# A change to a kernel

A Trainium2 kernel in raw Bass. Each change is traced through the code before it is run; then its result is given, and at the end why.

## The inputs

From the reference program:

~~~python
kernel_name = 'mk_gps_d2_gnn_r32_60f088'
~~~

The reference program's inputs, by name, type and shape:

~~~text
x: float32 [3125, 256]
src: int32 [50000]
dst: int32 [50000]
edge_type_6: int32 [50000]
edge_weight: float32 [50000]
L0_gnn_W: float32 [4, 256, 64]
L0_gnn_bias: float32 [4, 64]
L0_gnn_ln1_g: float32 [4, 64]
L0_gnn_ln1_b: float32 [4, 64]
L0_gnn_ln2_g: float32 [256]
L0_gnn_ln2_b: float32 [256]
L0_mix_Wqkv: float32 [256, 768]
L0_mix_Wout: float32 [256, 256]
L0_mix_gamma: float32 [256]
L0_ffn_Wr: float32 [256, 8]
L0_ffn_br: float32 [8]
L0_ffn_W1: float32 [8, 256, 256]
L0_ffn_b1: float32 [8, 256]
L0_ffn_g1: float32 [8, 256]
L0_ffn_be1: float32 [8, 256]
L0_ffn_m1: float32 [8, 256]
L0_ffn_v1: float32 [8, 256]
L0_ffn_W2: float32 [8, 256, 256]
L0_ffn_b2: float32 [8, 256]
L0_ffn_g2: float32 [8, 256]
L0_ffn_be2: float32 [8, 256]
L0_ffn_m2: float32 [8, 256]
L0_ffn_v2: float32 [8, 256]
L0_ffn_Wo: float32 [8, 256, 256]
L0_ffn_bo: float32 [8, 256]
L1_gnn_W: float32 [6, 256, 256]
L1_gnn_b: float32 [6, 256]
L1_gnn_in_proj_w: float32 [768, 256]
L1_gnn_in_proj_b: float32 [768]
L1_gnn_attn_out_w: float32 [256, 256]
L1_gnn_attn_out_b: float32 [256]
L1_gnn_proj_w: float32 [256, 256]
L1_gnn_proj_b: float32 [256]
L1_mix_ln1_w: float32 [256]
L1_mix_ln1_b: float32 [256]
L1_mix_Wx: float32 [256, 256]
L1_mix_bx: float32 [256]
L1_mix_Wq: float32 [32, 32]
L1_mix_Wk: float32 [32, 32]
L1_mix_Wv: float32 [32, 32]
L1_mix_Wo: float32 [256, 256]
L1_mix_bo: float32 [256]
L1_mix_ln2_w: float32 [256]
L1_mix_ln2_b: float32 [256]
L1_mix_W1: float32 [1024, 256]
L1_mix_b1: float32 [1024]
L1_mix_W2: float32 [256, 1024]
L1_mix_b2: float32 [256]
L1_ffn_router_w: float32 [32, 256]
L1_ffn_router_b: float32 [32]
L1_ffn_W1: float32 [32, 256, 64]
L1_ffn_b1: float32 [32, 64]
L1_ffn_W2: float32 [32, 64, 256]
L1_ffn_b2: float32 [32, 256]
~~~

## The kernel

This version passes the check below. Parts that the changes do not touch are left out, as marked.

~~~python
from contextlib import ExitStack
import numpy as np
import concourse.bass as bass
from concourse import mybir
F32 = mybir.dt.float32
I32 = mybir.dt.int32
U32 = mybir.dt.uint32
ALU = mybir.AluOpType
ACT = mybir.ActivationFunctionType
AX = mybir.AxisListType
NODES = 3125
D = 256
P = 125
TILES = NODES // P
# ... lines 15 to 18 left out
EDGES = 50000
ETILES = EDGES // P
EB = 8
EROWS = 100
EBLK = ETILES // EROWS
REL = 6
# ... lines 25 to 29 left out
EXP = 32
EH = 64
# ... lines 32 to 38 stand in the diff
LOOK = 4
TURNS = ETILES // EB
def gps_two_layers(nc, A, out):
    ctx = ExitStack()
    with ctx:
        def sb(name, shape, dt=F32):
            return ctx.enter_context(nc.sbuf_tensor(name, shape, dt))
        def sem(name):
            return ctx.enter_context(nc.semaphore(name))
        def dram(name, shape, dt=F32):
            return nc.dram_tensor(name, shape, dt, kind="Internal").ap()
        ps = [ctx.enter_context(nc.psum_tensor(f"bank{i}", [128, 512], F32)) for i in range(8)]
# ... lines 51 to 54 left out
        rows = sb("rows", [P, TILES * D])
        ident = sb("ident", [128, 128])
# ... lines 57 to 63 left out
        gather_col = (src0.bitcast(I32), src1.bitcast(I32))
        zeros = sb("zeros", [128, D + 1])
# ... lines 66 to 72 stand in the diff
        class Counted:
            def __init__(self, handle, base):
                self.sem, self.base = handle, base
        counts = {}
        def counted(name, total):
            if name not in counts:
                counts[name] = [sem(name), 0]
            handle, base = counts[name]
            counts[name][1] += total
            return Counted(handle, base)
        class Carver:
            def __init__(self):
                self.at = 0
# ... lines 86 to 90 left out
        phase_done = sem("phase_done")
        engines = 5
        def phase_end(e, n):
            e.drain().then_inc(phase_done, 1)
            e.wait_ge(phase_done, engines * n)
        job_done = sem("job_done")
        def job_end(e, n):
            e.drain().then_inc(job_done, 1)
            e.wait_ge(job_done, 3 * n)
        def weave(e, step, first, turns, pieces):
            with e.Fori(0, turns) as k:
                for u in range(EB):
                    step(e, first + k, u)
                    for piece in pieces.get(u, ()):
                        piece(k)
        paces = {n: sem(f"pace_{n}") for n in ("act", "pool", "dve", "pe")}
        def own(e, name):
            e.sem_inc(paces[name], 1)
        def tiles(e, body, n=2):
            turns = TILES // n
            with e.Fori(0, turns) as k:
                for u in range(n):
                    body(n * k + u, u, k)
            for u in range(TILES % n):
                body(n * turns + u, u, turns)
        def tiles_lagged(e, ahead, behind):
            ahead(0, 0, 0)
            with e.Fori(0, TILES // 2) as k:
                ahead(2 * k + 1, 1, k)
                behind(2 * k, 0, k)
                ahead(2 * k + 2, 0, k + 1)
                behind(2 * k + 1, 1, k)
            behind(TILES - 1, 0, TILES // 2)
        def col(ap, i, n=1):
            return ap[:, bass.ds(i, n)]
        def cm(v):
            return v.rearrange("(c p) n -> p c n", p=128)
        def as3(ap, b):
            return ap.rearrange("p (a b) -> p a b", b=b)
        def over(ap, n):
            return ap.unsqueeze(2).broadcast_to([ap.shape[0], ap.shape[1], n])
        def row_of(v, n, parts=128):
            return v.rearrange("(a n) -> a n", a=1).broadcast_to([parts, n])
# ... lines 134 to 144 left out
        class Norm:
            def __init__(s, src, dst, affine, nb=5, turned=True):
                s.src, s.dst, s.affine, s.nb, s.make_turned = src, dst, affine, nb, turned
                s.stats_ready = counted("ln_stats_ready", 1)
                s.rstd_ready = counted("ln_rstd_ready", 1)
                if turned:
                    s.stage_ready = counted("ln_stage_ready", TILES)
                    s.turned = counted("ln_turned", TILES + nb)
                    s.turned_out = counted("ln_turned_out", TILES + nb)
                c = Carver()
                c.at = NORM_AT
                s.st = c(P, TILES * 6)
                s.a, s.b, s.q, s.mean, s.var, s.rstd = [c(P, TILES) for _ in range(6)]
                s.stage = as3(c(P, nb * D), D)
                c.at += 4 * max(0, affine - 1)
                s.gcol, s.bcol = c(128, 2), c(128, 2)
# ... lines 161 to 174 left out
            def turn(s, e, t, u):
                e.wait_ge(s.stage_ready.sem, s.stage_ready.base + t + 1)
                e.wait_ge(s.turned_out.sem, s.turned_out.base + t + 1)
                e.transpose(ps[u][:, 0:P], s.stage[:, u, 0:128], ident[0:P, 0:P])
                e.transpose(ps[u][:, P:2 * P], s.stage[:, u, 128:256], ident[0:P, 0:P]).then_inc(s.turned.sem, 1)
# ... lines 180 to 203 left out
            def tensor(s, e):
                e.sem_inc(s.turned.sem, s.nb)
                tiles(e, lambda t, u, k: s.turn(e, t, u), s.nb)
# ... lines 207 to 213 left out
            def woven_tensor(s, e, step, first):
                e.sem_inc(s.turned.sem, s.nb)
                weave(e, step, first, TILES // s.nb, {2 * b + 1: [lambda k, b=b: s.turn(e, s.nb * k + b, b)] for b in range(s.nb)})
                s.turn(e, TILES - 1, 0)
            def woven_scalar(s, e, step, first):
                e.sem_inc(s.turned_out.sem, s.nb)
                weave(e, step, first, TILES // s.nb, {2 * b + 1: [lambda k, b=b: s.move(e, s.nb * k + b, b)] for b in range(s.nb)})
# ... lines 221 to 234 stand in the diff
                s.pick = as3(c(P, EB * P), P)
                s.sums = as3(c(P, EB * (D + 1)), D + 1)
                s.same = c(P, P)
                s.junk = c(P, P)
                s.count = c(P, 1)
                s.move = c(P, 1)
                s.gather_index = c(P, EB, I32)
                s.scatter_index = c(P, EB, I32)
                assert c.at <= JOBS_AT
# ... lines 244 to 248 left out
            def sync_turns(s, e, first, last):
                with e.Fori(first, last) as i:
                    for h in range(2):
                        e.wait_ge(s.picked.sem, s.picked.base + (i - 1) * EB + (h + 1) * (EB // 2))
                        s.sync_load(e, i, h)
            def pick_tile(s, e, i, u):
                n = i * EB + u
                if u % (EB // 2) == 0:
                    half = s.keys_loaded[u // (EB // 2)]
                    e.wait_ge(half.sem, half.base + 16 * (i + 1))
# ... lines 259 to 261 left out
                if s.la == 0:
                    e.tensor_scalar(s.pick[:, u, :], keys, col(key_col[0], n), col(weight_col, n),
                                    ALU.is_equal, ALU.mult)
# ... lines 265 to 271 stand in the diff
                e.drain()
                e.tensor_scalar(s.move, s.count, 1.0, col(spare_gap[s.la], n), ALU.min, ALU.mult)
                e.drain()
# ... lines 275 to 281 stand in the diff
                s.pick_tile(e, i + (u + LOOK) // EB, (u + LOOK) % EB)
            def vector_end(s, e):
# ... lines 284 to 295 stand in the diff
                e.indirect_dma_start(out=s.got[:, u, 0:D], out_offset=None, in_=s.table[:, :],
# ... lines 297 to 312 stand in the diff
            def gpsimd_step(s, e, i, u):
                s.scatter(e, i, u)
                s.gather(e, i + (u + LOOK) // EB, (u + LOOK) % EB)
            def gpsimd_end(s, e):
                for u in range(EB):
# ... lines 318 to 325 stand in the diff
                n = i * EB + u
                e.wait_ge(s.picked.sem, s.picked.base + n + 1)
                e.wait_ge(s.gathered[u].sem, s.gathered[u].base + 16 * (i + 1))
                e.wait_ge(s.sums_out.sem, s.sums_out.base + n + 1)
# ... lines 330 to 340 stand in the diff
                s.staged = counted("prj_staged", TILES)
                s.turned = counted("prj_turned", TILES + 2)
                s.moved = counted("prj_moved", TILES + 2)
                s.product = counted("prj_product", TILES + 2)
                s.used = counted("prj_used", TILES + 2)
                s.w = weights
                c = Carver()
                c.at = at
                s.stage = as3(c(P, 2 * D), D)
                s.lt = c(128, 2 * 2 * P).rearrange("p (u c n) -> p u c n", u=2, c=2)
                s.end = c.at
            def gpsimd(s, e, src):
                def fill(t, u, k):
                    e.wait_ge(s.turned.sem, s.turned.base + t + 1)
# ... lines 355 to 361 left out
            def turn(s, e, t, u):
                e.wait_ge(s.staged.sem, s.staged.base + t + 1)
                e.wait_ge(s.moved.sem, s.moved.base + t + 1)
                e.transpose(ps[u][:, 0:P], s.stage[:, u, 0:128], ident[0:P, 0:P])
                e.transpose(ps[u][:, P:2 * P], s.stage[:, u, 128:256], ident[0:P, 0:P]).then_inc(s.turned.sem, 1)
            def multiply(s, e, t, u):
                e.wait_ge(s.moved.sem, s.moved.base + t + 3)
                e.wait_ge(s.used.sem, s.used.base + t + 1)
                for c in range(2):
                    mm = e.matmul(ps[2 + u][0:P, 0:D], s.lt[:, u, c, :], s.w[:, c, :],
                                  start=(c == 0), stop=(c == 1))
                mm.then_inc(s.product.sem, 1)
            def move(s, e, t, u):
# ... lines 375 to 384 stand in the diff
            def out(s, u):
                return ps[2 + u][0:P, 0:D]
            def woven_tensor(s, e, step, first):
                e.sem_inc(s.turned.sem, 2)
# ... lines 389 to 405 left out
        class Attend:
            def __init__(s, at, scale, wqkv, bias, w_out):
# ... lines 408 to 522 left out
            def woven_vector(s, e, step, first, maxed):
# ... lines 524 to 552 left out
                def spread(t, u, k):
# ... lines 554 to 605 left out
        c.at = JOBS_AT
# ... lines 607 to 613 left out
        prj0 = Project(att0.m, att0.end)
        c.at = prj0.end
# ... lines 616 to 638 stand in the diff
            y = rows[:, lo * D:hi * D]
            mean, rs = (over(z[:, lo * heads:hi * heads], w) for z in (g_mean, g_rs))
# ... lines 641 to 664 left out
        gsem = {x: sem(f"gate_{x}") for x in ("lt_ready", "logits", "shifted", "exp")}
# ... lines 666 to 670 left out
        RW = REL * (D + 1)
# ... lines 672 to 681 stand in the diff
        c.at = at
# ... lines 683 to 691 left out
        scores = c(P, REL * REL * HEADS)
# ... lines 693 to 701 stand in the diff
        w_qkv1 = as3(c(128, 2 * 768), 768)
# ... lines 703 to 708 left out
        c.at = prj3.end
# ... lines 710 to 713 left out
        mlp_hidden_at = c.at
# ... lines 715 to 721 stand in the diff
        w_ao = as3(c(128, 2 * D), D)
        w_pr = as3(c(128, 2 * D), D)
        prj1.w, prj2.w = w_ao, w_pr
# ... lines 725 to 729 left out
        c.at = mlp_weights_at
# ... lines 731 to 734 left out
        assert c.at <= att1.m_at
        c.at = mlp_hidden_at
# ... lines 737 to 743 stand in the diff
        b_1 = c(128, 16)
# ... lines 745 to 763 stand in the diff
        ohT = rows[0:EXP, 0:NODES]
# ... lines 765 to 768 left out
        PRJ3_AT = ATT1_AT + TILES // 2
        LN4_AT = PRJ3_AT + TILES // 4
# ... lines 771 to 777 stand in the diff
        @block.sync
        def _(sp):
            sp.dma_start(as3(x_cur[:, :], D), A["x"].rearrange("(t p) d -> p t d", p=P)).then_inc(x_loaded, 16)
            for r, n in enumerate(("src", "dst", "edge_type_6")):
                sp.dma_start(as3(raw_i[r], P), A[n].rearrange("(a q j) -> q a j", q=EROWS, j=P)).then_inc(edge_loaded, 16)
            sp.dma_start(as3(raw_w, P), A["edge_weight"].rearrange("(a q j) -> q a j", q=EROWS, j=P)).then_inc(edge_loaded, 16)
            sp.wait_ge(edge_ready, 1)
            for la, k in enumerate((src_f, key1_f)):
                sp.dma_start(key_row[la].rearrange("(a q j) -> q a j", q=EROWS, j=P), as3(k, P)).then_inc(rows_written, 16)
            sp.wait_ge(rows_written, 32)
            phase_end(sp, 1)
# ... lines 789 to 795 stand in the diff
                msg[0].sync_load(sp, 0, h)
# ... lines 797 to 813 stand in the diff
            sp.dma_start(w_r[:, :, :], cm(A["L0_ffn_Wr"])).then_inc(ffn0_loaded, 16)
# ... lines 815 to 820 stand in the diff
                    sp.wait_ge(we_used, 2 * k + u + 1)
# ... lines 822 to 825 left out
            sp.dma_start(ln[3].gcol, A["mix1_ln1_w"]).then_inc(mix1_loaded, 16)
            sp.dma_start(ln[3].bcol, A["mix1_ln1_b"]).then_inc(mix1_loaded, 16)
            sp.dma_start(ln[4].gcol, A["mix1_ln2_w"]).then_inc(mix1_loaded, 16)
            sp.dma_start(ln[4].bcol, A["mix1_ln2_b"]).then_inc(mix1_loaded, 16)
            sp.dma_start(w_x[:, :, :], cm(A["L1_mix_Wx"])).then_inc(mix1_loaded, 16)
# ... lines 831 to 847 left out
            sp.dma_start(w_m1[:, :, :], cm(A["mix1_W1_T"])).then_inc(mlp_loaded, 16)
# ... lines 849 to 865 stand in the diff
            tiles(sp, load_rel)
            phase_end(sp, 12)
            sp.dma_start(w_ao[:, :, :], cm(A["gnn1_ao_T"])).then_inc(prj_loaded, 16)
            sp.dma_start(w_pr[:, :, :], cm(A["gnn1_pr_T"])).then_inc(prj_loaded, 16)
# ... lines 870 to 883 stand in the diff
            sp.dma_start(out.rearrange("(t p) d -> p t d", p=P), as3(x_cur[:, :], D)).then_inc(out_written, 16)
            sp.wait_ge(out_written, 16)
        @block.gpsimd
        def _(pool):
# ... lines 888 to 907 left out
            weave(pool, msg[0].gpsimd_step, NORM0_AT, TURNS - 1 - NORM0_AT, {})
# ... lines 909 to 922 stand in the diff
            pool.drain().then_inc(gparts, 1)
# ... lines 924 to 952 left out
            pool.sem_inc(asem["agg_free"], 1)
            def rel_sum(t, u, k):
                pool.wait_ge(rel_agg_loaded, 32 * (t + 1))
                pool.wait_ge(asem["turned"], t + 1)
                pool.tensor_tensor(agsum[:, :, :], ag1[:, 0, :, 0:D], ag1[:, 1, :, 0:D], ALU.add)
                pool.tensor_tensor(counts7[:, 0:REL].unsqueeze(2), ag1[:, 0, :, D:D + 1], ag1[:, 1, :, D:D + 1], ALU.add)
                pool.drain().then_inc(asem["summed"], 1)
                pool.sem_inc(asem["agg_free"], 1)
            def rel_prod(t, u, k):
                pool.wait_ge(asem["qkv_out"], REL * (t + 3))
                for i, r in enumerate(POOL_RELS):
                    pool.wait_ge(asem["pool_prod_used"], len(POOL_RELS) * t + i + 1)
                    pool.tensor_tensor(as3(pprod[:, i % 2, :], D), QK[:, u, r:r + 1, 0:D].broadcast_to([P, REL, D]),
                                       QK[:, u, :, D:2 * D], ALU.mult).then_inc(asem["pool_prod"], 1)
# ... lines 967 to 972 left out
            ln[5].gpsimd(pool)
# ... lines 974 to 979 stand in the diff
        @block.scalar
        def _(act):
# ... lines 982 to 996 left out
                act.wait_ge(gsem["logits"], t + 1)
                own(act, "act")
                act.activation(ltg[:, u, :, :], xnT[:, :, bass.ds(t * P, P)], ACT.Copy).then_inc(gsem["lt_ready"], 1)
# ... lines 1000 to 1004 left out
            with act.Fori(0, MOE // 2) as k:
                for u in range(2):
                    with act.Fori(0, CHUNKS) as c_:
                        ex = 2 * k + u
                        g = ex * CHUNKS + c_
                        for layer in range(2):
                            dst = (h1, h2)[layer]
                            for j in range(4):
                                h, oc = j // 2, j % 2
# ... lines 1014 to 1033 left out
            act.wait_ge(mlp_loaded, 64)
            act.sem_inc(m1_out, 4)
            def gelu(c_, j):
                h, oc = j // 8, j % 8
                off, n = HALVES[h]
                act.wait_ge(m1_mm, c_ * 16 + j + 1)
                act.activation(m_h[:, oc, off:off + n], ps[j % 4][:, 0:n], ACT.Gelu,
                               bias=b_m1[:, oc:oc + 1]).then_inc(m1_out, 1)
            with act.Fori(0, CHUNKS) as c_:
                for at, units, _ in MLP_PLAN:
# ... lines 1044 to 1059 stand in the diff
            phase_end(act, 11)
            act.sem_inc(asem["qkv_out"], 2 * REL)
            def rel_move(t, u, k):
                act.wait_ge(asem["turned"], t + 2)
                for b in range(3):
                    act.activation(aT[:, 4 * b:4 * b + 4, :], as3(ps[b][:, 0:4 * P], P), ACT.Copy).then_inc(asem["moved"], 1)
# ... lines 1066 to 1068 left out
                act.drain().then_inc(asem["moved"], 1)
# ... lines 1070 to 1096 left out
            phase_end(act, 15)
            def ro_fill(t, u, k):
# ... lines 1099 to 1111 stand in the diff
                for j in range(32):
                    h, pc = j // 16, j % 16
# ... lines 1114 to 1119 left out
        def _(pe):
# ... lines 1121 to 1130 left out
            att0.woven_tensor(pe, msg[0].tensor_step, 0, True)
            job_end(pe, 1)
# ... lines 1133 to 1139 stand in the diff
            pe.wait_ge(bn_ready, 1)
            pe.sem_inc(gsem["logits"], 2)
            def logits(t, u, k):
                pe.wait_ge(gsem["lt_ready"], t + 1)
# ... lines 1144 to 1146 left out
                mm.then_inc(gsem["logits"], 1)
# ... lines 1148 to 1150 left out
            with pe.Fori(0, MOE // 2) as k:
                for u in range(2):
                    pe.wait_ge(we_loaded[u], 48 * (k + 1))
                    own(pe, "pe")
                    with pe.Fori(0, CHUNKS) as c_:
                        g = (2 * k + u) * CHUNKS + c_
                        for layer in range(2):
                            for j in range(4):
                                h, oc = j // 2, j % 2
# ... lines 1160 to 1200 left out
            def hidden(c_, j):
                h, oc = j // 8, j % 8
# ... lines 1203 to 1208 left out
            def output(c_, i):
                pe.wait_ge(m1_out, c_ * 16 + 4 + (8 if (i + 1) * P <= HALVES[0][1] else 16))
                pe.wait_ge(m2_out, 5 * c_ + (5 if i == 0 else i + 4))
# ... lines 1212 to 1214 left out
                mm.then_inc(m2_mm, 1)
            with pe.Fori(0, CHUNKS) as c_:
                for at, units, y in MLP_PLAN:
                    step(pe, MLP_AT + MLP_TURNS * c_ + at // EB, at % EB)
                    for j in units:
# ... lines 1220 to 1237 stand in the diff
                                   start=(oc == 0), stop=(oc == 1))
            mm.then_inc(asem["fold"], 1)
            phase_end(pe, 11)
            pe.sem_inc(asem["turned"], 1)
            def rel_turn(t, u, k):
                pe.wait_ge(asem["summed"], t + 1)
# ... lines 1244 to 1248 left out
                pe.transpose(ps[7][0:REL + 1, 0:P], counts7, ident[0:P, 0:P]).then_inc(asem["turned"], 1)
            def rel_qkv(t, u, k):
                for r in range(REL):
                    pe.wait_ge(asem["moved"], 4 * t + 4)
# ... lines 1253 to 1268 left out
            ln[5].tensor(pe)
# ... lines 1270 to 1288 stand in the diff
                    h, pc = j // 16, j % 16
# ... lines 1290 to 1305 left out
        def _(v):
# ... lines 1307 to 1349 left out
            add_mix0(TILES - 1)
# ... lines 1351 to 1357 stand in the diff
                v.tensor_tensor(col(rows, t * D, D), prjg.out(u), gnn_rows[:, 0, :], ALU.add)
                v.drain().then_inc(prjg.used.sem, 1)
# ... lines 1360 to 1384 left out
            for i in (0, 1):
                b_, g_, be_, m_, _ = (bnp[:, 5 * i + q, :] for q in range(5))
# ... lines 1387 to 1393 left out
            v.wait_ge(gsem["logits"], TILES + 2)
# ... lines 1395 to 1461 left out
            def add_mlp(c_, i):
                t = c_ * TPC + i
                v.wait_ge(m2_mm, 5 * c_ + i + 1)
                v.tensor_tensor(m_o[:, i % 2, :], ps[6 + i % 2][0:P, 0:D], b_m2, ALU.add)
                v.drain().then_inc(m2_out, 1)
# ... lines 1467 to 1470 left out
            with v.Fori(0, CHUNKS) as c_:
                for n, (at, _, _) in enumerate(MLP_PLAN):
# ... lines 1473 to 1478 stand in the diff
            v.tensor_copy(row_mask, ident[0:REL + 1, 0:REL])
# ... lines 1480 to 1543 left out
            v.wait_ge(ffn1_loaded, 96)
# ... lines 1545 to 1567 stand in the diff
                v.drain()
                v.tensor_scalar(e_hot, ohT[:, bass.ds(c_ * CHUNK, CHUNK)], 1.0, None, ALU.mult)
                v.drain()
                for j in range(32):
# ... lines 1572 to 1574 left out
                    v.scalar_tensor_tensor(out=e_h[:, pc, off:off + n], in0=idxT[:, bass.ds(c_ * CHUNK + off, n)],
                                           scalar=e_col[:, pc:pc + 1], in1=e_h[:, pc, off:off + n],
                                           op0=ALU.is_equal, op1=ALU.mult).then_inc(x_masked, 1)
# ... lines 1578 to 1584 left out
def kernel(**inputs):
# ... lines 1586 to 1590 left out
    def cols(v):
# ... lines 1592 to 1627 left out
~~~

## The check

Each version is built for the chip and then run in the instruction-level simulator with its race detector on. The run must end, and the outputs must be finite and agree with the reference within bounds. A version can fail by a data race, a semaphore race, a deadlock, NaN or inf, wrong values, a read of memory that it has not written, or a refusal by the build. The simulator fills memory that was never written with NaN and refuses most reads of bytes that still belong to an earlier tile. The race detector takes semaphore waits and drains, with what follows from them, as order. Queue order serves between TensorE's matmuls and transposes, except in the row-tile case below; on another engine it does not order a compute instruction's write after an earlier compute instruction's read, whatever the distance. It also counts as data races, when nothing orders them, two engines on one PSUM bank and 32-partition quadrant, reads included; two matmuls from different row tiles of one tiling mode into one bank and quadrant; and two Pool instructions in which different Q7 cores both read or both write the same 16 partitions, the cores being counted from each operand's start partition. A wait on an engine's compute instruction covers its earlier compute instructions. Most reads of SBUF or PSUM bytes last written under another tensor's name are refused, padding included.

## Change 1, to the kernel above

~~~diff
--- before.py
+++ after.py
@@ -32,7 +32,7 @@
 HID = 1024
 EPS = 1e-5
 BN_EPS = 1e-3
-TABLES = 2
+TABLES = (4, 2)
 AGG_ROWS = (3328, 18944)
 WIDTH = (D, D + 1)
 SEGS = (NODES, REL * NODES)
@@ -66,7 +66,7 @@
         ARENA = 24300
         arena = sb("arena", [128, ARENA])
         xn_table = dram("xn_table", [NODES, D])
-        agg = [[dram(f"agg{la}_{k}", [AGG_ROWS[la], WIDTH[la]]) for k in range(TABLES)] for la in range(2)]
+        agg = [[dram(f"agg{la}_{k}", [AGG_ROWS[la], WIDTH[la]]) for k in range(TABLES[la])] for la in range(2)]
         key_row = [dram(f"key_row{la}", [EDGES]) for la in range(2)]
         JOBS_AT = 6400
         NORM_AT = ARENA - 1600
@@ -221,14 +221,14 @@
                 s.move(e, TILES - 1, 0)
         class Messages:
             def __init__(s, la, table):
-                s.la, s.table, s.width = la, table, WIDTH[la]
+                s.la, s.table, s.width, s.tables = la, table, WIDTH[la], TABLES[la]
                 s.keys_loaded = [counted(f"msg_keys_loaded{h}", 16 * TURNS) for h in range(2)]
                 s.picked = counted("msg_picked", ETILES)
                 s.merged = counted("msg_merged", ETILES + EB)
                 s.sums_out = counted("msg_sums_out", ETILES + 2)
-                s.retired = counted("msg_retired", ETILES + 6)
                 s.gathered = [counted(f"msg_gathered{u}", 16 * TURNS) for u in range(EB)]
-                s.scattered = [counted(f"msg_scattered{k}", 32 + 16 * (ETILES // TABLES)) for k in range(TABLES)]
+                s.lag = EB // s.tables
+                s.scattered = [counted(f"msg_scattered{k}", 16 * (s.lag + ETILES // s.tables)) for k in range(s.tables)]
                 c = Carver()
                 s.keys = c(128, EB * P)
                 s.got = as3(c(P, EB * (D + 1)), D + 1)
@@ -265,7 +265,7 @@
                 else:
                     e.tensor_scalar(s.pick[:, u, :], keys, col(key_col[1], n), None, ALU.is_equal)
                 e.drain()
-                e.wait_ge(s.retired.sem, s.retired.base + n + 1)
+                s.buffer_landed(e, i, u)
                 e.tensor_tensor_reduce(out=s.junk, in0=s.same, in1=earlier[:, :], scale=1.0, scalar=0.0,
                                        op0=ALU.mult, op1=ALU.add, accum_out=s.count)
                 e.tensor_copy(s.gather_index[:, u:u + 1], col(gather_col[s.la], n))
@@ -275,7 +275,7 @@
                 e.tensor_tensor(s.scatter_index[:, u:u + 1], s.move, col(key_col[s.la], n), ALU.add)
                 e.drain().then_inc(s.picked.sem, 1)
             def vector_start(s, e):
-                e.sem_inc(s.retired.sem, 6)
+                s.cleared(e)
                 for u in range(LOOK):
                     s.pick_tile(e, 0, u)
             def vector_step(s, e, i, u):
@@ -284,12 +284,18 @@
                 for u in range(EB - LOOK):
                     s.vector_step(e, TURNS - 1, u)
             def clear(s, e):
-                for k in range(TABLES):
-                    half = AGG_ROWS[s.la] // 2
-                    for h in range(2):
-                        e.dma_start(agg[s.la][k][h * half:(h + 1) * half, :].rearrange("(p a) d -> p a d", p=128),
-                                    zeros[:, 0:s.width].unsqueeze(1).broadcast_to([128, half // 128, s.width])
+                part = AGG_ROWS[s.la] // s.lag
+                for k in range(s.tables):
+                    for h in range(s.lag):
+                        e.dma_start(agg[s.la][k][h * part:(h + 1) * part, :].rearrange("(p a) d -> p a d", p=128),
+                                    zeros[:, 0:s.width].unsqueeze(1).broadcast_to([128, part // 128, s.width])
                                     ).then_inc(s.scattered[k].sem, 16)
+            def cleared(s, e):
+                for k in range(s.tables):
+                    e.wait_ge(s.scattered[k].sem, s.scattered[k].base + 16 * s.lag)
+            def buffer_landed(s, e, i, u):
+                table = s.scattered[u % s.tables]
+                e.wait_ge(table.sem, table.base + 16 * (i * s.lag + u // s.tables + 1))
             def gather(s, e, i, u):
                 e.wait_ge(s.picked.sem, s.picked.base + i * EB + u + 1)
                 own(e, "pool")
@@ -297,16 +303,17 @@
                                      in_offset=bass.IndirectOffsetOnAxis(ap=s.gather_index[:, u:u + 1], axis=0)
                                      ).then_inc(s.gathered[u].sem, 16)
             def scatter(s, e, i, u):
-                table = s.scattered[u % TABLES]
+                table = s.scattered[u % s.tables]
                 e.wait_ge(s.sums_out.sem, s.sums_out.base + i * EB + u + 3)
-                e.wait_ge(table.sem, table.base + 32 + 16 * (i * (EB // TABLES) + u // TABLES))
-                e.sem_inc(s.retired.sem, 1)
-                e.indirect_dma_start(out=agg[s.la][u % TABLES][:, :], in_=s.sums[:, u, 0:s.width], in_offset=None,
+                e.wait_ge(table.sem, table.base + 16 * (i * s.lag + u // s.tables + s.lag))
+                own(e, "pool")
+                e.indirect_dma_start(out=agg[s.la][u % s.tables][:, :], in_=s.sums[:, u, 0:s.width], in_offset=None,
                                      out_offset=bass.IndirectOffsetOnAxis(ap=s.scatter_index[:, u:u + 1], axis=0),
                                      compute_op=ALU.add).then_inc(table.sem, 16)
             def gpsimd_start(s, e):
                 e.memset(s.got[:, :, D:D + 1], 1.0)
                 e.drain()
+                s.cleared(e)
                 e.wait_ge(table_written, 16 * (s.la + 1))
                 for u in range(LOOK):
                     s.gather(e, 0, u)
@@ -318,8 +325,8 @@
                     s.scatter(e, TURNS - 1, u)
                     if u < EB - LOOK:
                         s.gather(e, TURNS - 1, u + LOOK)
-                for k in range(TABLES):
-                    e.wait_ge(s.scattered[k].sem, s.scattered[k].base + 32 + 16 * (ETILES // TABLES))
+                for k in range(s.tables):
+                    e.wait_ge(s.scattered[k].sem, s.scattered[k].base + 16 * (s.lag + ETILES // s.tables))
             def tensor_start(s, e):
                 e.sem_inc(s.merged.sem, EB)
             def tensor_step(s, e, i, u):
@@ -330,11 +337,12 @@
                 e.matmul(ps[4 + u % 2][0:P, 0:s.width], s.pick[:, u, :], s.got[:, u, 0:s.width],
                          start=True, stop=True).then_inc(s.merged.sem, 1)
             def scalar_start(s, e):
+                s.cleared(e)
                 e.sem_inc(s.sums_out.sem, 2)
             def scalar_step(s, e, i, u):
                 n = i * EB + u
                 e.wait_ge(s.merged.sem, s.merged.base + n + EB + 1)
-                e.wait_ge(s.retired.sem, s.retired.base + n + 1)
+                s.buffer_landed(e, i, u)
                 e.activation(s.sums[:, u, 0:s.width], ps[4 + u % 2][0:P, 0:s.width], ACT.Copy).then_inc(s.sums_out.sem, 1)
         class Project:
             def __init__(s, weights, at=0):
@@ -375,10 +383,10 @@
                 e.wait_ge(s.turned.sem, s.turned.base + t + 3)
                 e.wait_ge(s.product.sem, s.product.base + t + 1)
                 e.activation(s.lt[:, u, :, :], as3(ps[u][:, 0:2 * P], P), ACT.Copy).then_inc(s.moved.sem, 1)
-            def tensor(s, e):
+            def tensor(s, e, turn=None):
                 e.sem_inc(s.turned.sem, 2)
                 e.sem_inc(s.product.sem, 2)
-                tiles_lagged(e, lambda t, u, k: s.turn(e, t, u), lambda t, u, k: s.multiply(e, t, u))
+                tiles_lagged(e, turn or (lambda t, u, k: s.turn(e, t, u)), lambda t, u, k: s.multiply(e, t, u))
             def scalar(s, e):
                 e.sem_inc(s.moved.sem, 2)
                 tiles(e, lambda t, u, k: s.move(e, t, u))
@@ -616,23 +624,26 @@
         m0_st = c(P, TILES * 6)
         m0_a, m0_b, m0_q, m0_mean, m0_var, m0_rstd = [c(P, TILES) for _ in range(6)]
         m0_stats, m0_root = sem("mix0_stats"), sem("mix0_root")
+        mix0_end = c.at
         assert c.at <= NORM_AT
         msg = [Messages(0, xn_table), Messages(1, xn_table)]
         prjg = Project(None, 0)
         c = Carver()
-        c.at = prjg.end
+        c.at = mix0_end
         w_gnn0 = as3(c(128, 2 * D), D)
         prjg.w = w_gnn0
         gnn_rows = as3(c(P, 5 * D), D)
-        ag0 = c(P, 4 * D).rearrange("p (u k d) -> p u k d", u=2, k=2)
+        assert c.at <= NORM_AT
+        c.at = prjg.end
+        ag0 = c(P, 2 * TABLES[0] * D).rearrange("p (u k d) -> p u k d", u=2, k=TABLES[0])
         NG = TILES * HEADS
         g_st = c(P, NG * 6)
         g_a, g_b, g_q, g_mean, g_var, g_rs = [c(P, NG) for _ in range(6)]
         g_half = c(P, NG)
+        assert c.at <= mix0_end
         DVE_TILES = 17
         gnn0_loaded = sem("gnn0_loaded")
         agg0_loaded = [sem(f"agg0_loaded{u}") for u in range(2)]
-        agg0_free = sem("agg0_free")
         gvar, grstd, gparts = sem("gnn0_var"), sem("gnn0_rstd"), sem("gnn0_parts")
         def gnn0_norm(e, which, lo, hi, heads):
             w = D // heads
@@ -672,10 +683,13 @@
         QW = 3 * D
         c = Carver()
         xnT_flat = xnT[:, :, :].rearrange("p c n -> p (c n)")
+        c.at = ARENA - 2 * 2 * QW
         w_rq = [as3(xnT_flat[:, r * 2 * QW:(r + 1) * 2 * QW] if r < 4 else c(128, 2 * QW), QW) for r in range(REL)]
+        c.at = 0
         b_all = edge_cols[0:REL + 1, 0:QW]
         row_mask = c(REL + 1, REL)
         at = c.at
+        c.at = JOBS_AT
         w_relT = as3(c(128, 2 * RD), RD)
         w_in = as3(c(128, 2 * QW), QW)
         b_relT = as3(c(128, 2 * REL), REL)
@@ -693,9 +707,10 @@
         sc24 = c(P, REL * HEADS)
         pbar = c(P, REL * HEADS)
         vsum = c(P, D)
+        assert c.at <= ARENA - 2 * 2 * QW
         POOL_RELS = (2, 3, 4, 5)
         rel_agg_loaded = sem("rel_agg_loaded")
-        asem = {x: sem(f"relatt_{x}") for x in ("w", "fold", "fold_out", "consts", "agg_free", "summed", "turned", "moved",
+        asem = {x: sem(f"relatt_{x}") for x in ("w", "b", "fold", "fold_out", "consts", "agg_free", "summed", "turned", "moved",
                                                 "qkv", "qkv_out", "attended", "pool_prod", "pool_prod_used", "shifted", "exp")}
         c = Carver()
         c.at = JOBS_AT
@@ -715,7 +730,7 @@
         attended1 = sem("attended1")
         mix1_loaded, blk_cleared, blk_loaded, fold_mm, fold_out, bias_mm = (sem(f"mix1_{n}") for n in (
             "loaded", "blk_cleared", "blk_loaded", "fold_mm", "fold_out", "bias_mm"))
-        prj1 = Project(None, 0)
+        prj1 = Project(None, NORM_AT - 5000)
         prj2 = Project(None, prj1.end)
         c = Carver()
         c.at = prj2.end
@@ -737,7 +752,7 @@
         m_h = as3(c(128, 8 * CHUNK), CHUNK)
         m_o = p3_tmp
         assert c.at <= NORM_AT
-        mlp_loaded, m1_mm, m1_out, m2_mm, m2_out = (sem(f"mlp_{n}") for n in ("loaded", "m1_mm", "m1_out", "m2_mm", "m2_out"))
+        mlp_loaded, mlp_ended, m1_mm, m1_out, m2_mm, m2_out = (sem(f"mlp_{n}") for n in ("loaded", "ended", "m1_mm", "m1_out", "m2_mm", "m2_out"))
         c = Carver()
         w_1 = as3(c(128, 2 * EXP * EH), EXP * EH)
         w_2 = as3(c(128, 16 * D), D)
@@ -745,19 +760,22 @@
         w_ro = as3(c(128, 2 * EXP), EXP)
         b_ro = c(P, EXP)
         b_2 = c(EXP, D)
+        assert c.at <= NORM_AT - 5000
         e_col = c(128, 16)
         e_col_i = c(128, 16, I32)
         iota32 = c(P, EXP)
         iota32_i = c(P, EXP, I32)
+        ro_l, ro_c = [c(P, TILES * EXP) for _ in range(2)]
+        ro_m, ro_f = [c(P, TILES) for _ in range(2)]
+        e_number, e_number_i = c(EXP, 1), c(EXP, 1, I32)
+        ones_ro = c(P, 128)
         lt_ro = c(128, 4 * P).rearrange("p (u c n) -> p u c n", u=2, c=2)
-        ro_l = as3(c(P, 2 * EXP), EXP)
-        ro_m = as3(c(P, 2 * 8), 8)
-        ro_i = as3(c(P, 2 * 8, U32), 8)
-        ro_f = c(P, 2)
-        ro_h = as3(c(P, 2 * EXP), EXP)
         e_h = as3(c(128, 16 * CHUNK), CHUNK)
         ffn1_loaded = sem("ffn1_loaded")
-        rsem = {x: sem(f"route_{x}") for x in ("consts", "cols", "lt_ready", "logits", "ready", "turned", "copied")}
+        rsem = {x: sem(f"route_{x}") for x in ("consts", "lt_ready", "logits", "diagonal", "spread", "copied", "numbers")}
+        RO_BANK = 16
+        ro_diag = rows[:, NODES:2 * NODES]
+        RO_PIECES = [(at, min(512, NODES - at)) for at in range(0, NODES, 512)]
         x_mm, x_relu, x_masked, x_y, x_yout = (sem(f"moe1_{n}") for n in ("unit", "relu", "masked", "y", "y_out"))
         e_hot = c(EXP, CHUNK)
         idxT = xn_whole[:, 0:NODES]
@@ -771,7 +789,8 @@
         MLP_AT = LN4_AT + TILES // 4
         MLP_TURNS = 3
         MLP_END = MLP_AT + MLP_TURNS * CHUNKS
-        assert MLP_END < TURNS
+        FOLD_AT = MLP_END + 1
+        assert FOLD_AT + 2 < TURNS
         MLP_OUTPUT = {9: 0, 12: 1, 17: 2, 19: 3, 21: 4}
         MLP_PLAN = [(n, (n,) if n < 16 else (), MLP_OUTPUT.get(n)) for n in range(MLP_TURNS * EB)]
         block = ctx.enter_context(nc.Block())
@@ -789,7 +808,11 @@
             sp.dma_start(w_qkv0[:, :, :], cm(A["L0_mix_Wqkv"])).then_inc(mix0_loaded, 16)
             sp.dma_start(w_out0[:, :, :], cm(A["L0_mix_Wout"])).then_inc(mix0_loaded, 16)
             sp.dma_start(gamma0, row_of(A["L0_mix_gamma"], D, P)).then_inc(mix0_loaded, 16)
+            sp.dma_start(w_gnn0[:, :, :], cm(A["gnn0_W"])).then_inc(gnn0_loaded, 16)
+            for i, n in enumerate(("L0_gnn_bias", "L0_gnn_ln1_g", "L0_gnn_ln1_b", "L0_gnn_ln2_g", "L0_gnn_ln2_b")):
+                sp.dma_start(gnn_rows[:, i, :], row_of(A[n], D, P)).then_inc(gnn0_loaded, 16)
             sp.wait_ge(mix0_loaded, 48)
+            sp.wait_ge(gnn0_loaded, 96)
             phase_end(sp, 2)
             sp.dma_start(xn_table.rearrange("(t p) d -> p t d", p=P), as3(xn[:, :], D)).then_inc(table_written, 16)
             for h in range(2):
@@ -797,17 +820,12 @@
             msg[0].sync_turns(sp, 1, TURNS)
             sp.wait_ge(table_written, 16)
             phase_end(sp, 3)
-            sp.dma_start(w_gnn0[:, :, :], cm(A["gnn0_W"])).then_inc(gnn0_loaded, 16)
-            for i, n in enumerate(("L0_gnn_bias", "L0_gnn_ln1_g", "L0_gnn_ln1_b", "L0_gnn_ln2_g", "L0_gnn_ln2_b")):
-                sp.dma_start(gnn_rows[:, i, :], row_of(A[n], D, P)).then_inc(gnn0_loaded, 16)
             def load_agg(t, u, k):
-                sp.wait_ge(agg0_free, t + 1)
-                for tb in range(TABLES):
+                sp.wait_ge(prjg.turned.sem, prjg.turned.base + t + 1)
+                for tb in range(TABLES[0]):
                     sp.dma_start(ag0[:, u, tb, :], agg[0][tb][bass.ds(t * P, P), :]).then_inc(agg0_loaded[u], 16)
             tiles(sp, load_agg)
-            sp.wait_ge(gnn0_loaded, 96)
             phase_end(sp, 4)
-            phase_end(sp, 5)
             for i, n in enumerate(("L0_ffn_b1", "L0_ffn_g1", "L0_ffn_be1", "L0_ffn_m1", "L0_ffn_v1",
                                    "L0_ffn_b2", "L0_ffn_g2", "L0_ffn_be2", "L0_ffn_m2", "L0_ffn_v2")):
                 sp.dma_start(bnp[:, i, :], A[n]).then_inc(ffn0_loaded, 16)
@@ -815,6 +833,7 @@
             sp.dma_start(br_row, row_of(A["L0_ffn_br"], MOE, P)).then_inc(ffn0_loaded, 16)
             sp.dma_start(bo_rows.rearrange("p e d -> p (e d)"), row_of(A["L0_ffn_bo"], MOE * D, P)).then_inc(ffn0_loaded, 16)
             sp.wait_ge(ffn0_loaded, 13 * 16)
+            phase_end(sp, 5)
             phase_end(sp, 6)
             with sp.Fori(0, MOE // 2) as k:
                 for u in range(2):
@@ -849,17 +868,19 @@
             sp.dma_start(w_m2[:, :, :], A["mix1_W2_T"].rearrange("(c p) n -> p c n", p=128)).then_inc(mlp_loaded, 16)
             sp.dma_start(b_m1, A["mix1_b1"]).then_inc(mlp_loaded, 16)
             sp.dma_start(b_m2, row_of(A["L1_mix_b2"], D, P)).then_inc(mlp_loaded, 16)
-            msg[1].sync_turns(sp, PRJ3_AT + 1, TURNS)
-            phase_end(sp, 10)
+            msg[1].sync_turns(sp, PRJ3_AT + 1, MLP_END + 1)
+            sp.wait_ge(mlp_ended, 1)
             sp.dma_start(w_relT[:, :, :], cm(A["gnn1_W_T"])).then_inc(asem["w"], 16)
             sp.dma_start(w_in[:, :, :], cm(A["gnn1_in_T"])).then_inc(asem["w"], 16)
             sp.dma_start(b_relT[:, :, :], cm(A["gnn1_b_T"])).then_inc(asem["w"], 16)
-            sp.dma_start(b_all[REL:REL + 1, :], row_of(A["L1_gnn_in_proj_b"], QW, 1)).then_inc(asem["w"], 16)
-            sp.wait_ge(asem["w"], 64)
+            msg[1].sync_turns(sp, MLP_END + 1, TURNS)
+            phase_end(sp, 10)
+            sp.dma_start(b_all[REL:REL + 1, :], row_of(A["L1_gnn_in_proj_b"], QW, 1)).then_inc(asem["b"], 16)
+            sp.wait_ge(asem["b"], 16)
             phase_end(sp, 11)
             def load_rel(t, u, k):
                 sp.wait_ge(asem["agg_free"], t + 1)
-                for tb in range(TABLES):
+                for tb in range(TABLES[1]):
                     sp.dma_start(ag1[:, tb, :, :], agg[1][tb][0:REL * NODES, :]
                                  .rearrange("(r n) d -> n r d", r=REL)[bass.ds(t * P, P), :, :]
                                  ).then_inc(rel_agg_loaded, 16)
@@ -870,14 +891,14 @@
             sp.dma_start(b_ao, row_of(A["L1_gnn_attn_out_b"], D, P)).then_inc(prj_loaded, 16)
             sp.dma_start(b_pr, row_of(A["L1_gnn_proj_b"], D, P)).then_inc(prj_loaded, 16)
             sp.wait_ge(prj_loaded, 64)
-            phase_end(sp, 13)
-            phase_end(sp, 14)
-            phase_end(sp, 15)
             for d_, n in ((w_1, cm(A["ffn1_W1"])), (w_2, A["ffn1_W2"].rearrange("(c p) n -> p c n", p=128)), (w_ro, cm(A["ffn1_router_T"]))):
                 sp.dma_start(d_[:, :, :], n).then_inc(ffn1_loaded, 16)
             sp.dma_start(b_1, A["ffn1_b1"]).then_inc(ffn1_loaded, 16)
             sp.dma_start(b_ro, row_of(A["L1_ffn_router_b"], EXP, P)).then_inc(ffn1_loaded, 16)
             sp.dma_start(b_2, A["L1_ffn_b2"]).then_inc(ffn1_loaded, 16)
+            phase_end(sp, 13)
+            phase_end(sp, 14)
+            phase_end(sp, 15)
             sp.wait_ge(ffn1_loaded, 96)
             phase_end(sp, 16)
             phase_end(sp, 17)
@@ -909,14 +930,6 @@
             msg[0].gpsimd_end(pool)
             phase_end(pool, 3)
             pool.memset(g_half, -0.5)
-            pool.sem_inc(agg0_free, 2)
-            def add_tables(t, u, k):
-                pool.wait_ge(agg0_loaded[u], 32 * (k + 1))
-                pool.wait_ge(prjg.turned.sem, prjg.turned.base + t + 1)
-                pool.tensor_tensor(prjg.stage[:, u, :], ag0[:, u, 0, :], ag0[:, u, 1, :], ALU.add).then_inc(prjg.staged.sem, 1)
-                pool.wait_ge(prjg.staged.sem, prjg.staged.base + t + 1)
-                pool.sem_inc(agg0_free, 1)
-            tiles(pool, add_tables)
             pool.wait_ge(gvar, 1)
             pool.tensor_tensor(g_rs, g_var, g_half, ALU.pow).then_inc(grstd, 1)
             gnn0_norm(pool, 1, DVE_TILES, TILES, HEADS)
@@ -974,6 +987,8 @@
             phase_end(pool, 15)
             pool.iota(e_col_i, [[2, 16]], base=0, channel_multiplier=0)
             pool.iota(iota32_i, [[1, EXP]], base=0, channel_multiplier=0)
+            pool.iota(e_number_i, [[0, 1]], base=0, channel_multiplier=1)
+            pool.memset(ones_ro, 1.0)
             pool.drain().then_inc(rsem["consts"], 1)
             phase_end(pool, 16)
             phase_end(pool, 17)
@@ -1044,16 +1059,20 @@
                     step(act, MLP_AT + MLP_TURNS * c_ + at // EB, at % EB)
                     for j in units:
                         gelu(c_, j)
-            weave(act, step, MLP_END, TURNS - MLP_END, {})
+            job_end(act, 6)
+            weave(act, step, MLP_END, 1, {})
+            act.sem_inc(asem["fold_out"], 2)
+            for i in range(2 * REL):
+                step(act, FOLD_AT + i // EB, i % EB)
+                r, ic = i // 2, i % 2
+                act.wait_ge(asem["fold"], i + 1)
+                act.activation(w_rq[r][:, ic, 0:512], ps[2 * (i % 2)][:, :], ACT.Copy)
+                act.activation(w_rq[r][:, ic, 512:QW], ps[2 * (i % 2) + 1][:, 0:D], ACT.Copy).then_inc(asem["fold_out"], 1)
+            for u in range(2 * REL % EB, EB):
+                step(act, FOLD_AT + 1, u)
+            weave(act, step, FOLD_AT + 2, TURNS - FOLD_AT - 2, {})
             act.preload_act_table(ACT.Exp)
             phase_end(act, 10)
-            act.sem_inc(asem["fold_out"], 2)
-            for r in range(REL):
-                for ic in range(2):
-                    i = 2 * r + ic
-                    act.wait_ge(asem["fold"], i + 1)
-                    act.activation(w_rq[r][:, ic, 0:512], ps[2 * (i % 2)][:, :], ACT.Copy)
-                    act.activation(w_rq[r][:, ic, 512:QW], ps[2 * (i % 2) + 1][:, 0:D], ACT.Copy).then_inc(asem["fold_out"], 1)
             act.wait_ge(asem["fold"], 2 * REL + 1)
             act.activation(b_all[0:REL, 0:512], ps[4][0:REL, :], ACT.Copy)
             act.activation(b_all[0:REL, 512:QW], ps[5][0:REL, 0:D], ACT.Copy)
@@ -1099,13 +1118,11 @@
                 act.wait_ge(rsem["logits"], t + 1)
                 own(act, "act")
                 act.activation(lt_ro[:, u, :, :], xnT[:, :, bass.ds(t * P, P)], ACT.Copy).then_inc(rsem["lt_ready"], 1)
-            def ro_copy(t, u, k):
-                act.wait_ge(rsem["turned"], t + 1)
-                own(act, "act")
-                act.activation(ohT[:, bass.ds(t * P, P)], ps[2 + u][0:EXP, 0:P], ACT.Copy)
-                act.activation(idxT[:, bass.ds(t * P, P)], ps[4 + u][:, 0:P], ACT.Copy).then_inc(rsem["copied"], 1)
-            act.sem_inc(rsem["copied"], 2)
-            tiles_lagged(act, ro_fill, ro_copy)
+            tiles(act, ro_fill)
+            for i, (at, n) in enumerate(RO_PIECES):
+                act.wait_ge(rsem["spread"], i + 1)
+                act.activation(idxT[:, at:at + n], ps[i][:, 0:n], ACT.Copy)
+            act.drain().then_inc(rsem["numbers"], 1)
             phase_end(act, 16)
             act.sem_inc(x_relu, 4)
             with act.Fori(0, CHUNKS) as c_:
@@ -1133,7 +1150,15 @@
             prj0.woven_tensor(pe, msg[0].tensor_step, PRJ0_AT)
             weave(pe, msg[0].tensor_step, NORM0_AT, TURNS - NORM0_AT, {})
             phase_end(pe, 3)
-            prjg.tensor(pe)
+            def turn_tables(t, u, k):
+                pe.wait_ge(agg0_loaded[u], 16 * TABLES[0] * (k + 1))
+                pe.wait_ge(prjg.moved.sem, prjg.moved.base + t + 1)
+                for c_ in range(2):
+                    for tb in range(TABLES[0]):
+                        mm = pe.matmul(ps[u][:, c_ * P:(c_ + 1) * P], ag0[:, u, tb, c_ * 128:(c_ + 1) * 128],
+                                       ident[0:P, 0:P], start=(tb == 0), stop=(tb == TABLES[0] - 1), skip_group_check=True)
+                mm.then_inc(prjg.turned.sem, 1)
+            prjg.tensor(pe, turn_tables)
             phase_end(pe, 4)
             ln[1].tensor(pe)
             phase_end(pe, 5)
@@ -1220,18 +1245,23 @@
                         hidden(c_, j)
                     if y is not None:
                         output(c_, y)
-            weave(pe, step, MLP_END, TURNS - MLP_END, {})
+            job_end(pe, 6)
+            pe.sem_inc(mlp_ended, 1)
+            weave(pe, step, MLP_END, 1, {})
+            pe.wait_ge(asem["w"], 48)
+            for i in range(2 * REL):
+                step(pe, FOLD_AT + i // EB, i % EB)
+                r, ic = i // 2, i % 2
+                pe.wait_ge(asem["fold_out"], i + 1)
+                for lo, hi, b in ((0, 512, 2 * (i % 2)), (512, QW, 2 * (i % 2) + 1)):
+                    for oc in range(2):
+                        mm = pe.matmul(ps[b][:, 0:hi - lo], w_relT[:, oc, r * D + ic * 128:r * D + (ic + 1) * 128],
+                                       w_in[:, oc, lo:hi], start=(oc == 0), stop=(oc == 1))
+                mm.then_inc(asem["fold"], 1)
+            for u in range(2 * REL % EB, EB):
+                step(pe, FOLD_AT + 1, u)
+            weave(pe, step, FOLD_AT + 2, TURNS - FOLD_AT - 2, {})
             phase_end(pe, 10)
-            pe.wait_ge(asem["w"], 64)
-            for r in range(REL):
-                for ic in range(2):
-                    i = 2 * r + ic
-                    pe.wait_ge(asem["fold_out"], i + 1)
-                    for lo, hi, b in ((0, 512, 2 * (i % 2)), (512, QW, 2 * (i % 2) + 1)):
-                        for oc in range(2):
-                            mm = pe.matmul(ps[b][:, 0:hi - lo], w_relT[:, oc, r * D + ic * 128:r * D + (ic + 1) * 128],
-                                           w_in[:, oc, lo:hi], start=(oc == 0), stop=(oc == 1))
-                    mm.then_inc(asem["fold"], 1)
             for lo, hi, b in ((0, 512, 4), (512, QW, 5)):
                 for oc in range(2):
                     mm = pe.matmul(ps[b][0:REL, 0:hi - lo], b_relT[:, oc, :], w_in[:, oc, lo:hi],
@@ -1270,19 +1300,20 @@
             phase_end(pe, 15)
             pe.wait_ge(ffn1_loaded, 96)
             pe.sem_inc(rsem["logits"], 2)
-            def ro_logits(t, u, k):
+            def ro_logits(bank, t, u):
                 pe.wait_ge(rsem["lt_ready"], t + 1)
-                pe.wait_ge(rsem["ready"], t + 1)
                 for c_ in range(2):
-                    mm = pe.matmul(ps[u][0:P, 0:EXP], lt_ro[:, u, c_, :], w_ro[:, c_, :], start=(c_ == 0), stop=(c_ == 1))
+                    mm = pe.matmul(col(ps[bank][0:P, :], (t - bank * RO_BANK) * EXP, EXP), lt_ro[:, u, c_, :], w_ro[:, c_, :],
+                                   start=(c_ == 0), stop=(c_ == 1), skip_group_check=True)
                 mm.then_inc(rsem["logits"], 1)
-            def ro_turn(t, u, k):
-                pe.wait_ge(rsem["ready"], t + 3)
-                pe.wait_ge(rsem["copied"], t + 1)
-                pe.transpose(ps[2 + u][0:EXP, 0:P], ro_h[:, u, :], ident[0:P, 0:P])
-                pe.matmul(ps[4 + u][:, 0:P], ro_f[:, u:u + 1].broadcast_to([P, 128]), ident[0:P, 0:P],
-                          start=True, stop=True).then_inc(rsem["turned"], 1)
-            tiles_lagged(pe, ro_logits, ro_turn)
+            for bank, first, last in ((0, 0, RO_BANK), (1, RO_BANK, TILES)):
+                with pe.Fori(0, (last - first) // 2) as k:
+                    for u in range(2):
+                        ro_logits(bank, first + 2 * k + u, u)
+            ro_logits(1, TILES - 1, 0)
+            pe.wait_ge(rsem["diagonal"], 1)
+            for i, (at, n) in enumerate(RO_PIECES):
+                pe.matmul(ps[i][:, 0:n], ones_ro, ro_diag[:, at:at + n], start=True, stop=True).then_inc(rsem["spread"], 1)
             phase_end(pe, 16)
             with pe.Fori(0, CHUNKS) as c_:
                 for j in range(32):
@@ -1351,7 +1382,6 @@
             weave(v, step, NORM0_AT + TILES // 2, TURNS - 1 - NORM0_AT - TILES // 2, {})
             msg[0].vector_end(v)
             phase_end(v, 3)
-            v.wait_ge(gnn0_loaded, 96)
             v.sem_inc(prjg.used.sem, 2)
             def gnn0_rows(t, u, k):
                 v.wait_ge(prjg.product.sem, prjg.product.base + t + 3)
@@ -1473,6 +1503,7 @@
                     step(v, MLP_AT + MLP_TURNS * c_ + at // EB, at % EB)
                     if n and MLP_PLAN[n - 1][2] is not None:
                         add_mlp(c_, MLP_PLAN[n - 1][2])
+            job_end(v, 6)
             weave(v, step, MLP_END, TURNS - 1 - MLP_END, {})
             msg[1].vector_end(v)
             phase_end(v, 10)
@@ -1545,23 +1576,32 @@
             v.wait_ge(rsem["consts"], 1)
             v.tensor_copy(e_col, e_col_i)
             v.tensor_copy(iota32, iota32_i)
+            v.tensor_copy(e_number, e_number_i)
             v.drain()
             v.tensor_scalar(e_col[EH:128, :], e_col[EH:128, :], 1.0, None, ALU.add)
-            v.sem_inc(rsem["ready"], 2)
-            def route(t, u, k):
-                v.wait_ge(rsem["logits"], t + 3)
-                v.wait_ge(rsem["copied"], t + 1)
-                v.tensor_tensor(ro_l[:, u, :], ps[u][0:P, 0:EXP], b_ro, ALU.add)
-                v.drain()
-                v.max(ro_m[:, u, :], ro_l[:, u, :])
-                v.drain()
-                v.max_index(ro_i[:, u, :], ro_m[:, u, :], ro_l[:, u, :])
-                v.drain()
-                v.tensor_copy(ro_f[:, u:u + 1], ro_i[:, u, 0:1])
-                v.drain()
-                v.tensor_scalar(ro_h[:, u, :], iota32, ro_f[:, u:u + 1], None, ALU.is_equal)
-                v.drain().then_inc(rsem["ready"], 1)
-            tiles(v, route)
+            v.tensor_scalar(iota32, iota32, -1.0, float(EXP), ALU.mult, ALU.add)
+            v.drain()
+            v.wait_ge(rsem["logits"], TILES + 2)
+            l3, c3 = as3(ro_l, EXP), as3(ro_c, EXP)
+            for bank, first, last in ((0, 0, RO_BANK), (1, RO_BANK, TILES)):
+                n = last - first
+                v.tensor_tensor(l3[:, first:last, :], as3(ps[bank][0:P, 0:n * EXP], EXP),
+                                b_ro.unsqueeze(1).broadcast_to([P, n, EXP]), ALU.add)
+            v.drain()
+            v.tensor_reduce(ro_m, l3, AX.X, ALU.max)
+            v.drain()
+            v.tensor_tensor(c3, l3, over(ro_m, EXP), ALU.is_equal)
+            v.drain()
+            v.tensor_tensor(c3, c3, iota32.unsqueeze(1).broadcast_to([P, TILES, EXP]), ALU.mult)
+            v.drain()
+            v.tensor_reduce(ro_f, c3, AX.X, ALU.max)
+            v.drain()
+            v.tensor_scalar(ro_f, ro_f, -1.0, float(EXP), ALU.mult, ALU.add)
+            v.drain()
+            v.tensor_tensor(as3(ro_diag, P), ident[0:P, 0:P].unsqueeze(1).broadcast_to([P, TILES, P]), over(ro_f, P), ALU.mult)
+            v.drain().then_inc(rsem["diagonal"], 1)
+            v.wait_ge(rsem["numbers"], 1)
+            v.tensor_scalar(ohT, idxT[0:EXP, :], e_number, None, ALU.is_equal)
             phase_end(v, 16)
             v.sem_inc(x_yout, 5)
             with v.Fori(0, CHUNKS) as c_:
~~~

### Trace

1. Hunks in order.
   - `TABLES` becomes (4, 2); `agg` follows it.
   - `Messages`: `retired` goes and `lag = EB // s.tables` comes in; `scattered` is resized. `clear` and `scatter` are rewritten, `cleared` and `buffer_landed` are new, and `vector_start`, `gpsimd_start`, `scalar_start` and `gpsimd_end` change.
   - `Project.tensor` takes an optional `turn`.
   - Carving: `w_gnn0` and `gnn_rows` move to `mix0_end`, `ag0` gets 4 tables, `agg0_free` goes. `w_rq`, `w_relT` and `prj1` move.
   - Semaphores `asem["b"]` and `mlp_ended` are new; router buffers `ro_l`, `ro_c`, `ro_m`, `ro_f`, `e_number` and `ones_ro` are new or reshaped.
   - `FOLD_AT` is new.
   - SP: the gnn0, ffn0, fold and ffn1 loads come earlier; `load_agg` waits on `prjg.turned`.
   - Pool: `add_tables` is removed; an iota and a memset are added.
   - ACT and PE: the fold is woven into the message loop; `turn_tables` feeds `prjg`; the router is batched over banks 0 to 6.
   - DVE: batched router, `job_end(v, 6)`.

2. Scatter counts. Layer 0 has 4 tables, so lag is 2 and each semaphore totals 16*(2+100) = 1632. Layer 1 has lag 4 and base 1632 on tables 0 and 1. Clears: 3328/2 = 1664 = 13*128 rows and 18944/4 = 4736 = 37*128 rows, so both divide. Scatter (i=0, u=0) waits for 32, which is both clears. Scatter (0, 4) waits for 48, which is scatter 0 landed. Scatter (49, 7) waits for 16*(98+1+2) = 1616, the 99 earlier scatters plus the clears. One scatter per table is in flight, so no wait has competing increments.

3. Does `buffer_landed` protect slot u? At (i, u) it asks for 16*(i*lag + u//tables + 1). For layer 0 at (1, 0) that is 48: 32 of clears and the scatter of tile 0. It is the scatter of the same u one turn earlier, which is the owner of `sums[:, u]` and `scatter_index[:, u]`. In turn 0 the values 16 and 32 are covered by `cleared`, waited on by DVE, ACT and Pool. The vector picks n+4 after the scatter of n-4 has landed, and Pool issues scatter n-4 before that without needing the pick of n+4. No cycle there.

4. `turn_tables`. `ag0[:, u, tb, ...]` is [125, 128] stationary and `ident` [125, 125] is moving, so the output is [128, 125] at columns 0 to 124 or 125 to 249 of bank u. Four matmuls accumulate. The start for `c_=1` clears the bank's bits but not the data, as the Trainium skill's PSUM page states, and the first group is already finished. The sum is kept.

5. `load_agg` against `turn_tables`. PE starts with `sem_inc(s.turned.sem, 2)`, so t=0 and t=1 load at once. For t=2, `base + 3` is met by turn 0, the last reader of slot 0. `agg0_loaded[u]` rises 64 per visit and PE waits for 64*(k+1). At t=24, u=0 and k=12 the wait is 832 = 13*64. `prjg.moved` orders the reuse of bank u. This handoff closes.

6. What left with `add_tables`? The removed lines held `.then_inc(prjg.staged.sem, 1)` for 25 tiles. Does anything still count on those 25? `prjg` itself no longer waits on `staged`, because `turn_tables` replaces `s.turn`. But `Project.__init__` still runs `s.staged = counted("prj_staged", TILES)`, and `counted` keeps one handle per name and adds `total` to the base of every later caller.

7. The bases by hand, in creation order: `prj0` gets 0, `prjg = Project(None, 0)` gets 25, and the next Project gets 50. `prj3`, `prj1` and `prj2` are all made after `prjg` in the printed order, with bases 50, 75 and 100 in some order. Every one shares the single semaphore `prj_staged`.

8. The values at run time. `prj0` raises `prj_staged` by its 25 tiles. In the phase of `prjg` nothing raises it: PE increments only `prjg.turned` in `turn_tables`, and the Pool code now goes from `pool.memset(g_half, -0.5)` to `pool.wait_ge(gvar, 1)`. The semaphore stays at 25.

9. The next user of `Project.turn` has base 50. Its first turn executes `e.wait_ge(s.staged.sem, s.staged.base + t + 1)`, a wait for 51. Its own fill can supply at most tile 0 and tile 1, since `turned` was raised by 2; the fill of tile 2 waits for turn 0. The semaphore then reaches at most 27. Even all 25 fills would reach only 50. PE never passes, and the fill, move and product waits stand behind it.

10. Is the deficit made up elsewhere? No added line in the diff touches `staged`, and the total in `Project` stays `TILES` for every instance. The other counters of `prjg` keep their totals: `turned`, `product`, `moved` and `used` still get 25 plus 2. Only `staged` falls short. `Project.tensor` uses `turn or (lambda ...: s.turn(...))`, and only `prjg.tensor(pe, turn_tables)` passes an override. Part of the woven callers is left out, but `turn` itself is printed with its wait.

11. Fold: PE starts `asem["fold_out"]` users after ACT adds 2; i=0 waits for 1, i=2 waits for 3, met by ACT's evacuation of i=0. Banks 0 to 3 are used, apart from message banks 4 and 5. `mlp_ended` comes after `job_end(pe, 6)`, which ACT and DVE join. The loads of `w_relT` then follow. No earlier failure shows here.

12. Router: 16 tiles of 32 logits fill 512 columns of bank 0 and 9 tiles take 288 columns of bank 1. Both banks are read after `logits` reaches 27. Pieces of 512 cover 3125 in seven banks. `numbers` is raised after ACT's drain, before DVE writes `ohT`. This comes after the point where PE would already be stuck.

13. Moved loads: `w_gnn0` and `gnn_rows` are waited for before phase 2 ends and lie between `mix0_end` and `NORM_AT`, both bounded by asserts. Whether the ffn0 buffers overlap phase 5's users rests on lines left out, so no finding is drawn.

14. Weighing: the missing 25 increments of `prj_staged` stop the first later Project on every schedule, well before the outputs. No certain fault was found ahead of it. The forecast is a hang at the first `Project.turn` after `prjg`.

Verdict before the run: it deadlocks (chance of passing: 4 in 100).

### Result

The version failed with a data race.

~~~text
RaceCondition: Single-core race (core 0)
READ(arena) without proper synchronization with prior op WRITE(arena) which is Pool instruction #825, but this READ is only synchronized with Pool instructions through #824.
Prior Instruction I-801 :  PL Memset wait:S[phase_done]>=15 out=[dt.float32@arena_set+4260:[[24300, 125], [1, 100]]] mode=Const constant=3204448256 
Current Instruction I-803 :  PL TensorTensor wait:S[gnn0_var]>=1 out=[dt.float32@arena_set+4160:[[24300, 125], [1, 100]]] in=[dt.float32@arena_set+4060:[[24300, 125], [1, 100]], dt.float32@arena_set+4260:[[24300, 125], [1, 100]]] op=AluOpType.pow  update:S[gnn0_rstd]++1
~~~

## Trying a fix

The message names Pool Memset I-801, instruction #825, as the write of `g_half` at arena column 4260. Pool TensorTensor I-803, the `ALU.pow`, reads that column and is ordered only through #824. `pool.wait_ge(gvar, 1)` waits on a chain that never covers the memset. Before the change, `pool.wait_ge(prjg.staged.sem, ...)` in `add_tables` waited on adds queued behind the memset and so covered it. Deleting `add_tables` removed that order. A repair must complete the memset before the read; a drain directly behind it does so. The same deletion removed the 25 increments of `prj_staged` found missing in steps 6 to 10. Pool has to supply them in this phase, since the later bases of 50, 75 and 100 count on them.

~~~diff
--- before.py
+++ after.py
@@ -931,4 +931,6 @@
             phase_end(pool, 3)
             pool.memset(g_half, -0.5)
+            pool.drain()
+            pool.sem_inc(prjg.staged.sem, TILES)
             pool.wait_ge(gvar, 1)
             pool.tensor_tensor(g_rs, g_var, g_half, ALU.pow).then_inc(grstd, 1)
~~~

The drain orders the write of `g_half` before the pow, and nothing waits on Pool in between, so it adds no cycle. The added 25 bring `prj_staged` from 25 to 50, the base of the next Project, whose waits lie behind later phase ends and so are ordered after the increment. No buffer moves. The remaining risk is a second fault hidden so far in the moved loads, the woven fold or the router, where left-out lines decide the overlaps. Chance of passing: 80 in 100.

The patched version passed the check.

The run confirms that the patched lines pass the check; the version was not run on a chip. The drain removes the reported race and gives up no part of the change. It could as well stand between `pool.wait_ge(gvar, 1)` and the pow. The `sem_inc` restores the total on `prj_staged`, but no run tested either added line alone, so the predicted hang was never shown. The 25 did not have to come from Pool: a total of 0 for the `staged` of `prjg` would keep the later bases right as well.

## Why change 1 failed

The rule is the check's: outside TensorE, queue order is not order between a write and a later read, and a wait on an engine's compute instruction covers its earlier compute instructions. Each trip of `add_tables` waited on Pool's own `tensor_tensor`, which protected the memset as well.

Harm on a chip is not settled. The Trainium skill's GPSIMD page says a Pool instruction's completion does not hold back the next one, but the stale read it describes is of partitions that another core wrote. Here both operands cover the same 125 partitions from the same start, so each core likely reads its own share, and the wait on `gvar` lies between.

The trace in hindsight. Steps 6 and 8 passed over the fault. Step 8 even wrote that Pool "now goes from `pool.memset(g_half, -0.5)` to `pool.wait_ge(gvar, 1)`", yet used this only to count `staged`. Step 6 asked who still counts on the removed increments, not what the removed `pool.wait_ge(prjg.staged.sem, ...)` had ordered on Pool itself. The next printed line takes `g_half` as an operand, so asking who wrote it and which wait covers that write would have shown the race.

Step 14 therefore forecast the wrong first failure: this pair runs before `phase_end(pool, 4)`, ahead of the next Project's turns.

The hang is a sound second finding from the printed counts, though never run on its own, since the race stopped the version first. It rests in part on left-out lines: the body of the fill and the line that makes `prj3`. The counts in steps 2, 3, 5, 11 and 12 hold.

To carry over. When a block removed from the queue of an engine other than TensorE contained a wait that covered that engine's own earlier instructions, check each access before it against each later access by that engine to the same bytes, where at least one of the two writes: that wait may have been their only order.
